# A change to a kernel

A Trainium2 kernel in raw Bass for eight cores. Each change is traced through the code before it is run; then its result is given, and at the end why.

## The inputs

From the reference program:

~~~python
kernel_name = 'mk_seq_preln_d1_jaxref_1024_f81518'
def setup_inputs(seed: int = 0):
    np.random.seed(seed)
    _w = jnp.asarray
    def _L0_attn_setup():
        import jax, jax.numpy as jnp
        import numpy as np
        EPS = 1e-08
        key = jax.random.key(seed)
        k0, k1, k2, k3 = jax.random.split(key, 4)
        B, S, D = (8, 2048, 1024)
        scale = 1.0 / np.sqrt(D)
        x = jax.random.normal(k0, (B, S, D), dtype=jnp.float32)
        Wq = jax.random.normal(k1, (D, D), dtype=jnp.float32) * scale
        Wk = jax.random.normal(k2, (D, D), dtype=jnp.float32) * scale
        Wv = jax.random.normal(k3, (D, D), dtype=jnp.float32) * scale
        return {'x': x, 'Wq': Wq, 'Wk': Wk, 'Wv': Wv}
    _L0_attn_in = _L0_attn_setup()
    def _L0_ffn_setup():
        import jax, jax.numpy as jnp
        import numpy as np
        BLOCK = 16
        _GRID = jnp.array([0.0, 0.5, 1.0, 1.5, 2.0, 3.0, 4.0, 6.0], dtype=jnp.float32)
        _MID = jnp.array([0.25, 0.75, 1.25, 1.75, 2.5, 3.5, 5.0], dtype=jnp.float32)
        def fp4_quant_dequant(x):
            shape = x.shape
            xb = x.reshape(shape[:-1] + (shape[-1] // BLOCK, BLOCK))
            scale = jnp.max(jnp.abs(xb), axis=-1, keepdims=True) / 6.0
            scale = jnp.maximum(scale, jnp.float32(1e-12))
            xn = xb / scale
            idx = jnp.searchsorted(_MID, jnp.abs(xn))
            q = _GRID[idx] * jnp.sign(xn) * scale
            return q.reshape(shape)
        def fp4_linear(x, w):
            xq = fp4_quant_dequant(x)
            wq = fp4_quant_dequant(w)
            return jnp.einsum('bsk,nk->bsn', xq, wq)
        key = jax.random.key(seed)
        k1, k2, k3, k4 = jax.random.split(key, 4)
        H, I = (1024, 2816)
        x = jax.random.normal(k1, (4, 4096, H), dtype=jnp.float32)
        w_gate = jax.random.normal(k2, (I, H), dtype=jnp.float32) * 0.02
        w_up = jax.random.normal(k3, (I, H), dtype=jnp.float32) * 0.02
        w_down = jax.random.normal(k4, (H, I), dtype=jnp.float32) * 0.02
        return {'x': x, 'w_gate': w_gate, 'w_up': w_up, 'w_down': w_down}
    _L0_ffn_in = _L0_ffn_setup()
    _d = {
        "L0_attn_x": _L0_attn_in["x"],
        "L0_attn_Wq": _L0_attn_in["Wq"],
        "L0_attn_Wk": _L0_attn_in["Wk"],
        "L0_attn_Wv": _L0_attn_in["Wv"],
        "L0_ffn_w_gate": _L0_ffn_in["w_gate"],
        "L0_ffn_w_up": _L0_ffn_in["w_up"],
        "L0_ffn_w_down": _L0_ffn_in["w_down"],
    }
    _x0 = _d["L0_attn_x"]
    _d["L0_attn_x"] = jax.random.normal(jax.random.fold_in(jax.random.key(seed), 1), (32, 2048, 1024), dtype=_x0.dtype)
    del _x0
    return _d
~~~

## The kernel

This version passes the check below. Parts that the changes do not touch are left out, as marked.

~~~python
import numpy as np
import ml_dtypes
import contextlib
import concourse.bass as bass
import concourse.mybir as mybir
from concourse.bass_utils import run_bass_kernel_spmd
dt = mybir.dt
F32, F16, I16 = dt.float32, dt.float16, dt.int16
ALU = mybir.AluOpType
ACT = mybir.ActivationFunctionType
AX = mybir.AxisListType
D = 1024
DFF = 2816
NCORES = 8
_c = np.float64(np.pi) / 512.0
PI_HI = float(np.float32(_c))
PI_LO = float(np.float32(_c - np.float64(np.float32(_c))))
SCALE_UP = 16384.0
ACT_CONSTS = [1e-8]
INV_N2 = 2.0 / 1024.0
_CONST_CACHE = {}
def host_consts():
    if _CONST_CACHE:
        return _CONST_CACHE
    e = np.arange(512, dtype=np.int64)
    f = np.concatenate([np.arange(0, 512, 2), np.arange(1, 512, 2)]).astype(np.int64)
    fc = np.concatenate([f, [512]])
    mc = ((256 - np.outer(e, fc) + 512) % 1024) - 512
    ms = ((-np.outer(e, f[1:]) + 512) % 1024) - 512
    mc[mc == -512] = 0
    ms[ms == -512] = 0
    MF = np.concatenate([mc, ms], axis=1).astype(np.int16)
    t = np.arange(128)
    U = ((t[:, None] <= t[None, :]) * (2.0 / 1024.0)).astype(np.float16)
    _CONST_CACHE.update(MF=MF, U=U, IDENT=np.eye(128, dtype=np.float16))
    return _CONST_CACHE
def build(nb, seq):
    NT = nb * (seq // 128)
    NCH = seq // 128
    rows = nb * seq
    nc = bass.Bass("TRN2", target_bir_lowering=False)
    h_x = nc.dram_tensor("x", [rows, D], F32, kind="ExternalInput").ap()
    h_wq = nc.dram_tensor("wq", [D, D], F32, kind="ExternalInput").ap()
    h_wk = nc.dram_tensor("wk", [D, D], F32, kind="ExternalInput").ap()
    h_wv = nc.dram_tensor("wv", [D, D], F32, kind="ExternalInput").ap()
    h_wg = nc.dram_tensor("wg", [DFF, D], F32, kind="ExternalInput").ap()
    h_wu = nc.dram_tensor("wu", [DFF, D], F32, kind="ExternalInput").ap()
    h_wd = nc.dram_tensor("wd", [D, DFF], F32, kind="ExternalInput").ap()
    h_mf = nc.dram_tensor("mf", [D // 2, D], I16, kind="ExternalInput").ap()
    h_u = nc.dram_tensor("u", [128, 128], F16, kind="ExternalInput").ap()
    h_id = nc.dram_tensor("ident", [128, 128], F16, kind="ExternalInput").ap()
    h_out = nc.dram_tensor("out", [rows, D], F32, kind="ExternalOutput").ap()
    h_x2 = nc.dram_tensor("x2spill", [rows, D], F32, kind="Internal").ap()
    h_wuT = nc.dram_tensor("wuT", [128, 8 * DFF], F16, kind="Internal").ap()
    h_wdT = nc.dram_tensor("wdT", [128, 22 * D], F16, kind="Internal").ap()
    es = contextlib.ExitStack()
    SB = lambda n, s, d=F32: es.enter_context(nc.sbuf_tensor(n, s, d))
    SEM = lambda n: es.enter_context(nc.semaphore(n))
    cpool = SB("cpool", [128, len(ACT_CONSTS)])
    for i, v in enumerate(ACT_CONSTS):
        nc.const_aps.register(F32, v, cpool[:, i:i + 1])
    u16 = SB("u16", [128, 128], F16)
    r16 = SB("r16", [128, 128], F16)
    id16 = SB("id16", [128, 128], F16)
    mhalf = SB("mhalf", [128, 1])
    NXA = 7
    NQ = 2
    lsum = [SB(f"lsum_{r}", [128, 1]) for r in range(2)]
    lneg = [SB(f"lneg_{r}", [128, 1]) for r in range(2)]
    lsq = [SB(f"lsq_{r}", [128, 1]) for r in range(2)]
    vtmp = SB("vtmp", [128, 1])
    rsn = SB("rsn", [128, 1])
    nmn = SB("nmn", [128, NXA])
    rp1 = SB("rp1", [128, NXA])
    qbm = SB("qbm", [128, 64])
    qinv = SB("qinv", [128, 64])
    qsd = [SB(f"qsd_{r}", [128, 64]) for r in range(2)]
    st2 = [SB(f"st2_{r}", [128, 12]) for r in range(2)]
    mv2 = [SB(f"mv2_{r}", [128, 2]) for r in range(2)]
    ve2 = [SB(f"ve2_{r}", [128, 1]) for r in range(2)]
    rs2 = [SB(f"rs2_{r}", [128, 1]) for r in range(2)]
    nm2 = [SB(f"nm2_{r}", [128, 1]) for r in range(2)]
    xbm = SB("xbm", [128, 64])
    xsd = SB("xsd", [128, 64])
    xiv = SB("xiv", [128, 64])
    hbm, hsd, hiv = qbm, qsd[0], qinv
    P0, P1, PSD = [es.enter_context(nc.psum_tensor(n, [128, D], F32)) for n in ("ps0", "ps1", "psd")]
    PST = [es.enter_context(nc.psum_tensor(f"pst{i}", [128, D], F16)) for i in range(2)]
    with contextlib.ExitStack() as scope1:
        S1 = lambda n, s, d=F32: scope1.enter_context(nc.sbuf_tensor(n, s, d))
        F16b = S1("f16b", [128, 4 * D], F16)
        We = [S1("we_0", [128, 4 * D], F16)]
        Wo = [S1("wo_0", [128, 4 * D], F16)]
        wf = [S1(f"wf_{i}", [128, 2, D]) for i in range(2)]
        qnp = S1("qnp", [128, D], F16)
    WgT = SB("wgT", [128, 8 * DFF], F16)
    with contextlib.ExitStack() as scopeA:
        SA = lambda n, s, d=F32: scopeA.enter_context(nc.sbuf_tensor(n, s, d))
        G16 = {k: SA(f"g16_{k}", [128, 8 * D], F16) for k in "kqv"}
        A16 = SA("a16", [128, 8 * 512], F16)
        with contextlib.ExitStack() as scopeW:
            wf.append(scopeW.enter_context(nc.sbuf_tensor("wf_2", [128, 2, D], F32)))
        x_last = SA(f"x_{NXA - 1}", [128, D])
        xpad = SA("xpad", [128, D])
        x_sb = [SA(f"x_{i}", [128, D]) for i in range(NXA - 1)] + [x_last]
        xln = [SA(f"xln_{r}", [128, D], F16) for r in range(2)]
        xlnT = [SA(f"xlnT_{r}", [128, 8, 128], F16) for r in range(2)]
        fkq = [SA(f"fkq_{r}", [128, 2, D], F16) for r in range(2)]
        qraw = [SA(f"qraw_{i}", [128, D]) for i in range(2)]
        qn = SA("qn", [128, D], F16)
        q16 = [SA(f"q16_{i}", [128, D], F16) for i in range(2)]
        qT = [SA(f"qT_{i}", [128, 8, 128], F16) for i in range(2)]
        with contextlib.ExitStack() as scopeP:
            SP_ = lambda n, s, d=F32: scopeP.enter_context(nc.sbuf_tensor(n, s, d))
# ... lines 115 to 126 left out
        wT = [SA(f"wT_{r}", [128, 8, 128], F16) for r in range(2)]
    SB2 = SB
    WuT = SB2("wuT_sb", [128, 8 * DFF], F16)
    WdT = SB2("wdT_sb", [128, 22 * D], F16)
    NX = 5
    xr = [SB2(f"xr_{i}", [128, D]) for i in range(1, NX)]
    xr = [SB2("xr_0", [128, D])] + xr
    xf = SB2("xf", [128, D])
    xn = SB2("xn", [128, D], F16)
    xq = [SB2(f"xq_{r}", [128, D], F16) for r in range(2)]
    xqT = [SB2(f"xqT_{r}", [128, 8, 128], F16) for r in range(2)]
    sil = [SB2(f"sil_{i}", [128, 512]) for i in range(3)]
    hf = [SB2(f"hf_{m}", [128, 1024]) for m in range(3)]
    hn = SB2("hn", [128, 1024], F16)
    hq = [SB2(f"hq_{m}", [128, 1024], F16) for m in range(2)]
    hqT = [SB2(f"hqT_{r}", [128, 22, 128], F16) for r in range(2)]
    JCH = [(o, min(512, DFF - o)) for o in range(0, DFF, 512)]
    SEC = [(0, 1024), (1024, 1024), (2048, 768)]
    NJ = len(JCH)
    jobs = [("u", i, 0, D) for i in range(22)] + [("g", i, 0, D) for i in range(22)]
    for i in range(8):
        for off in range(0, DFF, D):
            jobs.append(("d", i, off, min(D, DFF - off)))
    NW = len(jobs)
    h_wsrc = {"g": h_wg, "u": h_wu, "d": h_wd}
    NQST = [sum(1 for j in range(r, NW, 2) if jobs[j][0] != "g") for r in range(2)]
    NPRE = 8
    def jobs_of(i):
        if i < 0:
            return list(range(NPRE))
        if i <= 1:
            return [NPRE, NPRE + 1] if i == 1 else []
        return [NPRE + i] if NPRE + i < NW else []
    PRO = NT - 3
    assert NW - NPRE <= PRO - 1
    s_const, s_u, s_ang, s_sin = map(SEM, ("const", "u", "ang", "sin"))
    s_mf = [SEM(f"mf{i}") for i in range(4)]
    s_wf = [SEM(f"wf{i}") for i in range(3)]
    s_we, s_wo, s_gpe, s_g, s_r16 = map(SEM, ("we", "wo", "gpe", "g", "r16"))
    s_id, s_tr, s_te = map(SEM, ("idl", "tr", "te"))
    s_a = SEM("a")
    s_x = [SEM(f"xld{i}") for i in range(NXA)]
    s_st = [SEM(f"st{i}") for i in range(NXA)]
    s_ls, s_ln, s_lq, s_rs, s_xln = map(SEM, ("ls", "ln", "lq", "rs", "xln"))
    s_k, s_q, s_v, s_cu, s_cr, s_inv = map(SEM, ("k", "q", "v", "cu", "cr", "inv"))
    s_ek, s_eq, s_ev, s_sq, s_ua, s_ch = map(SEM, ("ek", "eq", "ev", "sq", "ua", "ch"))
    s_un, s_z, s_w, s_x2 = map(SEM, ("un", "z", "w", "x2"))
    s_qld = [SEM("qld0"), SEM("qld1")]
    s_qz = SEM("qz")
    s_qs = SEM("qs")
    s_qst = [SEM("qst0"), SEM("qst1")]
    s_wu = [SEM(f"wu{j}") for j in range(NJ)]
    s_wd = [SEM(f"wd{m}") for m in range(3)]
    s_xr = [SEM(f"xr{i}") for i in range(NX)]
    s_bn2, s_rs2, s_xf = map(SEM, ("bn2", "rs2", "xf"))
    s_xqz = SEM("xqz")
    s_gu, s_sil, s_h, s_hqz = map(SEM, ("gu", "sil", "h", "hqz"))
    s_dn, s_res = map(SEM, ("dn", "res"))
    s_out = [SEM(f"out{i}") for i in range(NX)]
    def b3(ap):
        return ap.rearrange("p (b k) -> p b k", k=16)
    def bc(ap, n):
        return ap.unsqueeze(2).broadcast_to((128, n, 16))
    def by_half(ap):
        return ap.rearrange("p (h g f) -> p g h f", h=2, g=2)
    def PSG(n):
        return (P0, P1, PSD)[n % 3]
    def jobs_k(i):
        return {0: [2, 3], 1: [5]}.get(i, [])
    def jobs_q(i):
        return {0: [4], 1: [6]}.get(i, [])
    def jobs_v(i):
        return {1: [7]}.get(i, []) + (jobs_of(i - 1) if i >= 1 else [])
    def flips():
        yield from (("a", ec) for ec in range(4))
        yield from (("j", j) for j in range(2))
        yield from (("x", t) for t in range(2))
        for i in range(NT):
            yield from (("j", j) for j in jobs_k(i))
            if i >= 2:
                yield ("w", i - 2)
            yield from (("j", j) for j in jobs_q(i))
            if 1 <= i and i + 1 < NT:
                yield ("x", i + 1)
            yield from (("j", j) for j in jobs_v(i))
            if i == NT - 1:
                yield ("fx", 0)
# ... lines 214 to 225 left out
    TN = {key: n for n, key in enumerate(flips())}
    def made(key):
        return TN[key] + 1
    def flip(pe, key, src, nblk):
        n = TN[key]
        if n >= 2:
            pe.wait_ge(s_te, n - 1)
        for b in range(nblk):
            mm = pe.transpose(PST[n % 2][:, b * 128:(b + 1) * 128],
                              src[:, b * 128:(b + 1) * 128], id16[:])
        mm.then_inc(s_tr, 1)
    def unflip(s, key, dst, nblk):
        n = TN[key]
        s.wait_ge(s_tr, n + 1)
        s.copy(dst, PST[n % 2][:, 0:nblk * 128].rearrange("p (k n) -> p k n", k=nblk)).then_inc(s_te, 1)
    QZ, QM = 6, 4
    def qnb(j):
        return qnp if j < NPRE and j % 2 == 1 else qn
    def nst(j, r):
        return sum(1 for i in range(r, j, 2) if jobs[i][0] != "g")
    def quant_a(v, src, bm, sd, iv, dst, w, sem, base):
        nbk = w // 16
        v.tensor_reduce(bm[:, 0:nbk], b3(src), AX.X, ALU.max,
                        apply_absolute_value=True).then_inc(sem, 1)
        v.wait_ge(sem, base + 1)
        v.tensor_scalar(sd[:, 0:nbk], bm[:, 0:nbk], SCALE_UP / 6.0, SCALE_UP * 1e-12,
                        ALU.mult, ALU.max).then_inc(sem, 1)
        v.wait_ge(sem, base + 2)
        v.reciprocal(iv[:, 0:nbk], sd[:, 0:nbk]).then_inc(sem, 1)
        v.wait_ge(sem, base + 3)
        v.tensor_tensor(b3(dst), b3(src), bc(iv[:, 0:nbk], nbk), ALU.mult).then_inc(sem, 1)
    def quant_bits(v, n16, sem, base):
        bits = n16.bitcast(I16)
        v.wait_ge(sem, base + 4)
        v.tensor_scalar(bits, bits, 255.0, None, ALU.add).then_inc(sem, 1)
        v.wait_ge(sem, base + 5)
        v.tensor_scalar(bits, bits, -512, None, ALU.bitwise_and).then_inc(sem, 1)
    def quant_b(v, n16, sd, dst, w, sem, base):
        nbk = w // 16
        quant_bits(v, n16, sem, base)
        v.wait_ge(sem, base + 6)
        v.tensor_tensor(b3(dst), b3(n16), bc(sd[:, 0:nbk], nbk), ALU.mult).then_inc(sem, 1)
    def row(t):
        return t * 128
    def xrload(sp, t):
        if t >= NX:
            sp.wait_ge(s_out[t % NX], 16 * (t // NX))
        sp.wait_ge(s_st[t % NXA], 16 * (t // NXA + 1))
        sp.dma_start(xr[t % NX][:], h_x2[row(t):row(t) + 128, :]).then_inc(s_xr[t % NX], 16)
    def wu_load(g, j):
        o, w = JCH[j]
        g.dma_start(WuT[:, 8 * o:8 * (o + w)], h_wuT[:, 8 * o:8 * (o + w)]).then_inc(s_wu[j], 16)
    def wd_load(g):
        for m, (o, w) in enumerate(SEC):
            g0, g1 = o // 128, (o + w) // 128
            g.dma_start(WdT[:, g0 * D:g1 * D], h_wdT[:, g0 * D:g1 * D]).then_inc(s_wd[m], 16)
    def ffn_sync(sp):
        sp.wait_ge(s_un, 2 * NT)
        for t in range(3, NT):
            xrload(sp, t)
        for i in range(NX):
            n = len(range(i, NT, NX))
            if n:
                sp.wait_ge(s_out[i], 16 * n)
    def stats2(g, t):
        r = t % 2
        g.wait_ge(s_bn2, 3 * t + 3)
        if t >= 2:
            g.wait_ge(s_xf, t - 1)
        g.tensor_scalar(ve2[r][:], mv2[r][:, 1:2], 1e-5, None, ALU.add).then_inc(s_rs2, 1)
        g.wait_ge(s_rs2, 3 * t + 1)
        g.tensor_tensor(rs2[r][:], ve2[r][:], mhalf[:], ALU.pow).then_inc(s_rs2, 1)
        g.wait_ge(s_rs2, 3 * t + 2)
        g.tensor_scalar(nm2[r][:], mv2[r][:, 0:1], rs2[r][:], -1.0, ALU.mult,
                        ALU.mult).then_inc(s_rs2, 1)
    def xstore(g, t):
        g.wait_ge(s_x2, 3 * t + 3)
        g.dma_start(h_x2[row(t):row(t) + 128, :], x_sb[t % NXA][:]).then_inc(s_st[t % NXA], 16)
    def ffn_gpsimd(g):
        def store(t):
            g.wait_ge(s_res, t + 1)
            g.dma_start(h_out[row(t):row(t) + 128, :], xr[t % NX][:]).then_inc(s_out[t % NX], 16)
        xstore(g, NT - 1)
        g.wait_ge(s_inv, NT)
        for i in range(NXA):
            g.wait_ge(s_st[i], 16 * len(range(i, NT, NXA)))
        wd_load(g)
        for t in range(NT):
            if t >= 2:
                store(t - 2)
            if t + 2 < NT:
                stats2(g, t + 2)
        store(NT - 2)
        store(NT - 1)
    def xnorm(s, t):
        s.wait_ge(s_rs2, 3 * t + 3)
        if t >= 1:
            s.wait_ge(s_xqz, 7 * (t - 1) + 4)
        else:
            s.wait_ge(s_qs, NW)
        s.activation(xf[:], xr[t % NX][:], ACT.Identity, bias=nm2[t % 2][:],
                     scale=rs2[t % 2][:]).then_inc(s_xf, 1)
    def ev_fx(s, t):
        if t >= 2:
            s.wait_ge(s_gu, NJ * (t - 1))
        elif t == 0:
            for r in range(2):
                s.wait_ge(s_qst[r], 16 * NQST[r])
        unflip(s, ("fx", t), xqT[t % 2][:], 8)
    def ev_w(s, t):
        if t >= 2:
            s.wait_ge(s_inv, t - 1)
        unflip(s, ("w", t), wT[t % 2][:], 8)
    def ffn_scalar(s):
        def silu(t, j):
            o, w = JCH[j]
            n = NJ * t + j
            s.wait_ge(s_gu, n + 1)
            if n >= 3:
                s.wait_ge(s_h, n - 2)
            elif n >= 1:
                s.wait_ge(s_z, 4 * NT - 2)
            s.activation(sil[n % 3][:, 0:w], PSF(n)[:, 0:w], ACT.Silu).then_inc(s_sil, 1)
        def ev_h(t, m):
            o, w = SEC[m]
            if t >= 2:
                s.wait_ge(s_dn, t - 1)
            unflip(s, ("fh", t, m), hqT[t % 2][:, o // 128:(o + w) // 128, :], w // 128)
# ... lines 354 to 385 left out
    def xstats(v, t):
        r = t % 2
        v.wait_ge(s_xr[t % NX], 16 * (t // NX + 1))
        if t >= 2:
            v.wait_ge(s_rs2, 3 * (t - 1))
        v.bn_stats(st2[r][:, 0:6], xr[t % NX][:, 0:512]).then_inc(s_bn2, 1)
        v.bn_stats(st2[r][:, 6:12], xr[t % NX][:, 512:1024]).then_inc(s_bn2, 1)
        v.wait_ge(s_bn2, 3 * t + 2)
        v.bn_aggr(mv2[r][:], st2[r][:]).then_inc(s_bn2, 1)
    def xquant_a(v, t):
        v.wait_ge(s_xf, t + 1)
        if t >= 1:
            v.wait_ge(s_xqz, 7 * t)
        quant_a(v, xf[:], xbm, xsd, xiv, xn[:], D, s_xqz, 7 * t)
    def xquant_b(v, t):
        if t >= 2:
            v.wait_ge(s_tr, made(("fx", t - 2)))
        elif t == 0:
            v.wait_ge(s_te, made(("j", NW - 1)))
        quant_b(v, xn[:], xsd, xq[t % 2][:], D, s_xqz, 7 * t)
    def inv_dst(t):
        return P0 if t == NT - 2 else P1
    def x2(v, t):
        i = t % NXA
        ev, od = inv_dst(t)[:, 0:512], inv_dst(t)[:, 512:1024]
        x = x_sb[i]
        x3 = x[:].rearrange("p (h n) -> p h n", h=2)
        v.wait_ge(s_inv, t + 1)
        v.wait_ge(s_xln, t + 1)
        v.wait_ge(s_rs, 4 * t + 4)
        v.scalar_tensor_tensor(x3, x3, rp1[:, i:i + 1],
                               ev.unsqueeze(1).broadcast_to((128, 2, 512)), ALU.mult,
                               ALU.add).then_inc(s_x2, 1)
        v.wait_ge(s_x2, 3 * t + 1)
        v.scalar_tensor_tensor(x[:, 0:512], x[:, 0:512], nmn[:, i:i + 1], od, ALU.add,
                               ALU.add).then_inc(s_x2, 1)
        v.scalar_tensor_tensor(x[:, 512:1024], x[:, 512:1024], nmn[:, i:i + 1], od, ALU.add,
                               ALU.subtract).then_inc(s_x2, 1)
    def hmul(v, t, j):
        o, w = JCH[j]
        n = NJ * t + j
        m = j // 2
        v.wait_ge(s_sil, n + 1)
        if t >= 1:
            v.wait_ge(s_hqz, 7 * (3 * (t - 1) + m) + 4)
        v.tensor_tensor(hf[m][:, o - 1024 * m:o - 1024 * m + w], sil[n % 3][:, 0:w],
                        PSF(n)[:, 512:512 + w], ALU.mult).then_inc(s_h, 1)
    def ffn_vector(v):
        def hquant_a(t, m):
            o, w = SEC[m]
            n = 3 * t + m
            v.wait_ge(s_h, NJ * t + 2 * m + 2)
            if n >= 1:
                v.wait_ge(s_hqz, 7 * n)
            quant_a(v, hf[m][:, 0:w], hbm, hsd, hiv, hn[:, 0:w], w, s_hqz, 7 * n)
        def hquant_b(t, m):
            o, w = SEC[m]
            n = 3 * t + m
            if n >= 2:
                t2, m2 = divmod(n - 2, 3)
                v.wait_ge(s_tr, made(("fh", t2, m2)))
            quant_b(v, hn[:, 0:w], hsd, hq[n % 2][:, 0:w], w, s_hqz, 7 * n)
        def tail(t):
            v.wait_ge(s_dn, t + 1)
            v.tensor_tensor(xr[t % NX][:], xr[t % NX][:], PSN(t)[:], ALU.add).then_inc(s_res, 1)
        hquant_a(0, 0)
        x2(v, NT - 1)
# ... lines 453 to 486 left out
    def PSU(u):
        return (P0, PSD, P1)[u % 3]
    def PSF(n):
        t, j = divmod(n, NJ)
        return (P0, P1, PSD, P0, PSD, P1)[j] if t == 0 else PSU(7 * (t - 1) + j)
    def PSN(t):
        return PSU(7 * t + 6) if t < NT - 1 else PSU(7 * (NT - 1))
    def pair_free(pe, u):
        t, j = divmod(u - 3, 7)
        if u < 3:
            pe.wait_ge(s_h, 4 + u)
        elif j < 6:
            pe.wait_ge(s_h, NJ * (t + 1) + j + 1)
        else:
            pe.wait_ge(s_res, t + 1)
    def gu(pe, t, j):
# ... lines 503 to 505 left out
        if j == 0:
            pe.wait_ge(s_te, made(("fx", t)))
        if t == 0:
            pe.wait_ge(s_wu[j], 16)
# ... lines 510 to 527 left out
    def ffn_tensor(pe):
        def down(t):
            r = t % 2
            pe.wait_ge(s_te, made(("fh", t, 2)))
            if t == 0:
                for m in range(3):
# ... lines 534 to 541 left out
        def fx(t):
            pe.wait_ge(s_xqz, 7 * t + 7)
            flip(pe, ("fx", t), xq[t % 2], 8)
        def fh(t, m):
            n = 3 * t + m
            pe.wait_ge(s_hqz, 7 * n + 7)
            flip(pe, ("fh", t, m), hq[n % 2], SEC[m][1] // 128)
# ... lines 549 to 573 left out
    def sync(sp):
        def xload(t):
            i = t % NXA
            if t >= NXA:
                sp.wait_ge(s_st[i], 16 * (t // NXA))
            sp.dma_start(x_sb[i][:], h_x[row(t):row(t) + 128, :]).then_inc(s_x[i], 16)
        def qload(j):
            m, i, off, wid = jobs[j]
            if j >= 2:
                sp.wait_ge(s_qz, QZ * (j - 2) + QM)
            sp.dma_start(qraw[j % 2][:, 0:wid],
                         h_wsrc[m][i * 128:(i + 1) * 128, off:off + wid]).then_inc(s_qld[j % 2], 16)
        def qstore(j):
            m, i, off, wid = jobs[j]
            r = j % 2
            if m == "g":
                return
            sp.wait_ge(s_te, made(("j", j)))
            if m == "u":
                o, w = JCH[i * 128 // 512]
# ... lines 594 to 602 left out
        def wload(i):
            ki, c = divmod(i, 4)
            if i >= 3:
                sp.wait_ge(s_wo, i - 2)
            src = (h_wk, h_wq, h_wv)[ki].rearrange("(h e) d -> e h d", h=2)
            sp.dma_start(wf[i % 3][:], src[c * 128:(c + 1) * 128, :, :]).then_inc(s_wf[i % 3], 16)
# ... lines 609 to 619 left out
        xload(3)
        qload(4)
        qload(5)
        qstore(0)
        qload(6)
        qstore(1)
        qload(7)
        for j in range(2, 5):
            qstore(j)
        prev = []
        for i in range(NT + 1):
            if 1 <= i and i + 3 < NT:
                xload(i + 3)
            if i == 0:
                qload(NPRE)
                qstore(5)
                qload(NPRE + 1)
                qstore(6)
            if i == 1:
                qstore(7)
            cur = jobs_of(i)
            for j in prev:
                qstore(j)
            if i == PRO - 1:
                for r in range(2):
                    sp.wait_ge(s_qst[r], 16 * NQST[r])
                xrload(sp, 0)
            if i == NT - 1:
                sp.wait_ge(s_tr, made(("x", NT - 1)))
                xrload(sp, 1)
            if i == NT:
                sp.wait_ge(s_v, NT)
                xrload(sp, 2)
            for j in cur:
                if j + 2 < NW:
                    qload(j + 2)
            prev = cur
        ffn_sync(sp)
    def gpsimd(g):
        for i, cv in enumerate(ACT_CONSTS):
            g.memset(cpool[:, i:i + 1], cv).then_inc(s_const, 1)
        g.memset(mhalf[:], -0.5).then_inc(s_const, 1)
        g.wait_ge(s_const, len(ACT_CONSTS) + 1)
        def ln_mean(t):
            r = t % 2
            g.wait_ge(s_ls, t + 1)
            if t >= 2:
                g.wait_ge(s_rs, 4 * (t - 1))
            g.tensor_scalar(lneg[r][:], lsum[r][:], -1.0 / D, None, ALU.mult).then_inc(s_ln, 1)
        def ln_scale(t):
            i = t % NXA
            r = t % 2
            g.wait_ge(s_lq, t + 1)
            if t >= 1:
                g.wait_ge(s_xln, t)
                g.wait_ge(s_rs, 4 * t)
            g.tensor_scalar(vtmp[:], lsq[r][:], 1.0 / D, 1e-5, ALU.mult, ALU.add).then_inc(s_rs, 1)
            g.wait_ge(s_rs, 4 * t + 1)
            g.tensor_tensor(rsn[:], vtmp[:], mhalf[:], ALU.pow).then_inc(s_rs, 1)
            g.wait_ge(s_rs, 4 * t + 2)
            g.wait_ge(s_ln, t + 1)
            g.tensor_tensor(nmn[:, i:i + 1], lneg[r][:], rsn[:], ALU.mult).then_inc(s_rs, 1)
            g.tensor_scalar(rp1[:, i:i + 1], rsn[:], 1.0, None, ALU.add).then_inc(s_rs, 1)
        def usum(t):
            g.wait_ge(s_sq, t + 1)
            g.tensor_tensor(uu[:, :, 1:512], uu[:, :, 1:512], uu[:, :, 513:1024],
                            ALU.add).then_inc(s_ua, 1)
        def wq_scale(j):
            m, i, off, wid = jobs[j]
            nbk = wid // 16
            g.wait_ge(s_qz, QZ * j + QZ)
            if j >= 2:
                g.wait_ge(s_tr, made(("j", j - 2)))
            g.tensor_tensor(b3(q16[j % 2][:, 0:wid]), b3(qnb(j)[:, 0:wid]),
                            bc(qsd[j % 2][:, 0:nbk], nbk), ALU.mult).then_inc(s_qs, 1)
        def normx(t):
            g.wait_ge(s_rs, 4 * t + 3)
            g.tensor_scalar(xln[t % 2][:], x_sb[t % NXA][:], rsn[:],
                            nmn[:, t % NXA:t % NXA + 1], ALU.mult, ALU.add).then_inc(s_xln, 1)
        for t in range(2):
            ln_mean(t)
            ln_scale(t)
            normx(t)
        for j in range(5):
            wq_scale(j)
        for i in range(NT + 2):
            if i >= 3:
                xstore(g, i - 3)
            if i + 2 < NT:
                ln_mean(i + 2)
            if i == NT - 1:
                stats2(g, 1)
                g.wait_ge(s_k, NT)
                wu_load(g, 0)
                wu_load(g, 1)
                g.wait_ge(s_q, NT)
                wu_load(g, 2)
                wu_load(g, 3)
            if i < NT:
                usum(i)
            if i + 2 < NT:
                ln_scale(i + 2)
                normx(i + 2)
            if i == 0:
                for j in range(5, NPRE):
                    wq_scale(j)
            for j in jobs_of(i):
                wq_scale(j)
            if i == PRO:
                stats2(g, 0)
            if i == NT:
                g.wait_ge(s_v, NT)
                wu_load(g, 4)
                wu_load(g, 5)
        ffn_gpsimd(g)
    def scalar(s):
        def lnsum(t):
            r = t % 2
            s.wait_ge(s_x[t % NXA], 16 * (t // NXA + 1))
            if t >= 2:
                s.wait_ge(s_tr, made(("x", t - 2)))
                s.wait_ge(s_ln, t - 1)
            s.activation(xln[r][:], x_sb[t % NXA][:], ACT.Identity,
                         accum_out=lsum[r][:]).then_inc(s_ls, 1)
        def lnsq(t):
            r = t % 2
            s.wait_ge(s_ln, t + 1)
            s.wait_ge(s_ls, t + 1)
            if t >= 2:
                s.wait_ge(s_rs, 4 * (t - 1))
            s.activation(xln[r][:], x_sb[t % NXA][:], ACT.Square, bias=lneg[r][:],
                         accum_out=lsq[r][:]).then_inc(s_lq, 1)
        def evac_g(n):
            s.wait_ge(s_gpe, n + 1)
            kn, dc = "kqv"[n // 8], n % 8
            s.copy(by_half(G16[kn][:, dc * D:(dc + 1) * D]),
                   PSG(n)[:].rearrange("p (g h f) -> p g h f", g=2, h=2)).then_inc(s_g, 1)
        def ev_j(j):
            m, i, off, wid = jobs[j]
            r = j % 2
            if m == "g":
                dst = WgT[:].rearrange("p (k n) -> p k n", k=8)[:, :, i * 128:(i + 1) * 128]
            else:
                if nst(j, r) > 0:
                    s.wait_ge(s_qst[r], 16 * nst(j, r))
                dst = qT[r][:, 0:wid // 128, :]
            unflip(s, ("j", j), dst, wid // 128)
        for ec in range(4):
            s.dma_start(mfs[ec][:], h_mf[ec * 128:(ec + 1) * 128, :]).then_inc(s_mf[ec], 16)
        s.wait_ge(s_const, len(ACT_CONSTS) + 1)
        for ec in range(4):
            s.wait_ge(s_ang, 2 * ec + 2)
            s.activation(F16b[:, ec * D:(ec + 1) * D], angb[ec % 2][:], ACT.Sin).then_inc(s_sin, 1)
        for n in range(24):
            evac_g(n)
            if n == 19:
                ev_j(0)
            if n == 21:
                ev_j(1)
            if n == 11:
                lnsum(0)
            if n == 12:
                lnsq(0)
            if n == 13:
                lnsum(1)
            if n == 14:
                lnsq(1)
            if n == 7:
                for ec in range(4):
                    unflip(s, ("a", ec), A16[:].rearrange("p (k n) -> p k n", k=8)
                           [:, :, ec * 128:(ec + 1) * 128], 8)
        s.wait_ge(s_g, 24)
        def ev_x(t):
            if t >= 2:
                s.wait_ge(s_v, t - 1)
            unflip(s, ("x", t), xlnT[t % 2][:], 8)
        ev_x(0)
        ev_x(1)
        for i in range(NT):
            r = i % 2
            s.wait_ge(s_k, i + 1)
            if i >= 2:
                s.wait_ge(s_un, 2 * (i - 1))
            s.copy(fkq[r][:, 0, :], P0[:]).then_inc(s_ek, 1)
            for j in jobs_k(i):
                ev_j(j)
            if i >= 2:
                ev_w(s, i - 2)
            if i + 2 < NT:
                lnsum(i + 2)
            if i == NT - 1:
                xnorm(s, 1)
            s.wait_ge(s_q, i + 1)
            s.copy(fkq[r][:, 1, :], P1[:]).then_inc(s_eq, 1)
            for j in jobs_q(i):
                ev_j(j)
            if 1 <= i and i + 1 < NT:
                ev_x(i + 1)
            s.wait_ge(s_ek, i + 1)
            s.wait_ge(s_eq, i + 1)
            if i >= 1:
                s.wait_ge(s_ch, 4 * i)
            s.activation(uu[:], fkq[r][:], ACT.Square).then_inc(s_sq, 1)
            if i + 2 < NT:
                lnsq(i + 2)
            s.wait_ge(s_v, i + 1)
            if i >= 2:
                s.wait_ge(s_z, 4 * (i - 1))
            s.copy(fv[r][:], P0[:]).then_inc(s_ev, 1)
            if i == NT - 1:
                ev_fx(s, 0)
            u = uu[:, :, 0:513]
            s.wait_ge(s_ua, i + 1)
            s.activation(u, u, ACT.Ln).then_inc(s_ch, 1)
            s.wait_ge(s_ch, 4 * i + 1)
            s.activation(u, u, ACT.Exp, scale=0.5).then_inc(s_ch, 1)
            s.wait_ge(s_ch, 4 * i + 2)
            s.activation(u, u, ACT.Ln, bias=1e-8, scale=1.0).then_inc(s_ch, 1)
            s.wait_ge(s_ch, 4 * i + 3)
            if i >= 1:
                s.wait_ge(s_un, 2 * i)
            s.activation(nn[:, :, 0:513], u, ACT.Exp, scale=-1.0).then_inc(s_ch, 1)
            for j in jobs_v(i):
                ev_j(j)
            if i == PRO:
                xnorm(s, 0)
        ffn_scalar(s)
    def vector(v):
        def wfold(i):
            ki, c = divmod(i, 4)
            r = ki % 2
            v.wait_ge(s_wf[i % 3], 16 * (i // 3 + 1))
            if ki == 2:
                v.wait_ge(s_gpe, 8)
            v.tensor_tensor(We[r][:, c * D:(c + 1) * D], wf[i % 3][:, 0, :], wf[i % 3][:, 1, :],
                            ALU.add).then_inc(s_we, 1)
            v.tensor_tensor(Wo[r][:, c * D:(c + 1) * D], wf[i % 3][:, 0, :], wf[i % 3][:, 1, :],
                            ALU.subtract).then_inc(s_wo, 1)
        v.wait_ge(s_u, 16)
        v.tensor_scalar(r16[:], u16[:], -1.0, INV_N2, ALU.mult, ALU.add).then_inc(s_r16, 1)
        for ec in range(4):
            r = ec % 2
            v.wait_ge(s_mf[ec], 16)
            if ec >= 2:
                v.wait_ge(s_sin, ec - 1)
            v.tensor_scalar(angb[r][:], mfs[ec][:], PI_HI, None, ALU.mult).then_inc(s_ang, 1)
            v.wait_ge(s_ang, 2 * ec + 1)
            v.scalar_tensor_tensor(angb[r][:], mfs[ec][:], PI_LO, angb[r][:], ALU.mult,
                                   ALU.add).then_inc(s_ang, 1)
            wfold(ec)
        def wq_a(j):
            m, i, off, wid = jobs[j]
            nbk = wid // 16
            src, sd, iv, dst = qraw[j % 2][:, 0:wid], qsd[j % 2], qinv, qnb(j)[:, 0:wid]
            v.wait_ge(s_qld[j % 2], 16 * (j // 2 + 1))
            if j >= 1:
                v.wait_ge(s_qz, QZ * j)
            if j >= NPRE:
                v.wait_ge(s_qs, j)
            elif j >= 2:
                v.wait_ge(s_qs, j - 1)
            v.tensor_reduce(qbm[:, 0:nbk], b3(src), AX.X, ALU.max,
                            apply_absolute_value=True).then_inc(s_qz, 1)
            v.wait_ge(s_qz, QZ * j + 1)
            v.tensor_scalar(sd[:, 0:nbk], qbm[:, 0:nbk], SCALE_UP / 6.0, SCALE_UP * 1e-12,
                            ALU.mult, ALU.max).then_inc(s_qz, 1)
            v.wait_ge(s_qz, QZ * j + 2)
            v.reciprocal(iv[:, 0:nbk], sd[:, 0:nbk]).then_inc(s_qz, 1)
            v.wait_ge(s_qz, QZ * j + 3)
            v.tensor_tensor(b3(dst), b3(src), bc(iv[:, 0:nbk], nbk), ALU.mult).then_inc(s_qz, 1)
        def wq_b(j):
            m, i, off, wid = jobs[j]
            bits = qnb(j)[:, 0:wid].bitcast(I16)
            v.wait_ge(s_qz, QZ * j + QM)
            v.tensor_scalar(bits, bits, 255.0, None, ALU.add).then_inc(s_qz, 1)
            v.wait_ge(s_qz, QZ * j + QM + 1)
            v.tensor_scalar(bits, bits, -512, None, ALU.bitwise_and).then_inc(s_qz, 1)
        for i in range(4, 12):
            wfold(i)
        v.wait_ge(s_te, made(("a", 3)))
        A3 = A16[:].rearrange("p (k n) -> p k n", k=8)
        v.tensor_scalar(A3[0:1, 0:8:4, :], A3[0:1, 0:8:4, :], 0.5, None, ALU.mult).then_inc(s_a, 1)
        for j in range(NPRE):
            wq_a(j)
            wq_b(j)
        def unit(t):
            r = t % 2
            v.wait_ge(s_ch, 4 * t + 4)
            if t >= 2:
                v.wait_ge(s_w, 4 * (t - 1))
            v.tensor_tensor(kq[r][:, :, 0:513], fkq[r][:, :, 0:513], nn[:, :, 0:513],
                            ALU.mult).then_inc(s_un, 1)
            v.tensor_tensor(kq[r][:, :, 513:1024], fkq[r][:, :, 513:1024], nn[:, :, 1:512],
                            ALU.mult).then_inc(s_un, 1)
        def half2(ap):
            return ap.rearrange("p (h f) -> p h f", h=2)
        def zmul(t):
            r = t % 2
            k_, f_, z_ = kq[r][:, 0, :], fv[r][:], z_s[r]
            v.wait_ge(s_ev, t + 1)
            v.wait_ge(s_un, 2 * t + 2)
            if t >= 1:
                v.wait_ge(s_z, 4 * t)
            if t >= 2:
                if (t - 2) % NCH == NCH - 1:
                    v.wait_ge(s_cu, t - 1)
                else:
                    v.wait_ge(s_cr, (t - 2) - (t - 2) // NCH + 1)
            v.tensor_tensor(z_[:], k_, f_, ALU.mult).then_inc(s_z, 1)
            v.tensor_tensor(half2(zx[:]), half2(k_), half2(f_)[:, ::-1, :], ALU.mult).then_inc(s_z, 1)
            v.wait_ge(s_z, 4 * t + 1)
            v.tensor_tensor(z_[:, 1:512], z_[:, 1:512], z_[:, 513:1024], ALU.subtract).then_inc(s_z, 1)
            v.wait_ge(s_z, 4 * t + 3)
            v.tensor_tensor(z_[:, 513:1024], zx[:, 1:512], zx[:, 513:1024], ALU.add).then_inc(s_z, 1)
        def wmul(t):
            r = t % 2
            q_, w_ = kq[r][:, 1, :], w_s[r]
            v.wait_ge(s_cu, t + 1)
            if t >= 1:
                v.wait_ge(s_w, 4 * t)
            if t >= 2:
                v.wait_ge(s_tr, made(("w", t - 2)))
            v.tensor_tensor(w_[:], PSD[:], q_, ALU.mult).then_inc(s_w, 1)
            v.tensor_tensor(half2(wx[:]), half2(PSD[:])[:, ::-1, :], half2(q_), ALU.mult).then_inc(s_w, 1)
            v.wait_ge(s_w, 4 * t + 1)
            v.tensor_tensor(w_[:, 1:512], w_[:, 1:512], w_[:, 513:1024], ALU.add).then_inc(s_w, 1)
            v.wait_ge(s_w, 4 * t + 3)
            v.tensor_tensor(w_[:, 513:1024], wx[:, 1:512], wx[:, 513:1024],
                            ALU.subtract).then_inc(s_w, 1)
        for i in range(NT):
            if i >= 1:
                unit(i - 1)
                zmul(i - 1)
            for j in jobs_of(i):
                wq_a(j)
                wq_b(j)
            if i == PRO + 1:
                xquant_a(v, 0)
            if i == NT - 1:
                xquant_a(v, 1)
            if i >= 1:
                wmul(i - 1)
            if i >= 2:
                x2(v, i - 2)
            if i == PRO:
                xstats(v, 0)
            if i == PRO + 1:
                xquant_b(v, 0)
                xstats(v, 1)
        unit(NT - 1)
        zmul(NT - 1)
        hmul(v, 0, 0)
        wmul(NT - 1)
        hmul(v, 0, 1)
        x2(v, NT - 2)
        hmul(v, 0, 2)
        xquant_b(v, 1)
        ffn_vector(v)
    def tensor(pe):
        def fold(ki, c, dc, dst):
            we, wo = We[ki % 2], Wo[ki % 2]
            table = by_half(F16b[:, c * D:(c + 1) * D])
            pe.matmul(dst[:, 0:512], we[:, c * D + dc * 128:c * D + (dc + 1) * 128],
                      table[:, 0], start=(c == 0), stop=(c == 3))
            return pe.matmul(dst[:, 512:1024], wo[:, c * D + dc * 128:c * D + (dc + 1) * 128],
                             table[:, 1], start=(c == 0), stop=(c == 3))
        def fj(j):
            pe.wait_ge(s_qs, j + 1)
            flip(pe, ("j", j), q16[j % 2], jobs[j][3] // 128)
        for ki in range(2):
            for dc in range(8):
                n = 8 * ki + dc
                if n >= 3:
                    pe.wait_ge(s_g, n - 2)
                for c in range(4):
                    if dc == 0:
                        pe.wait_ge(s_wo, 4 * ki + c + 1)
                        if ki == 0:
                            pe.wait_ge(s_sin, c + 1)
                    mm = fold(ki, c, dc, PSG(n))
# ... lines 1000 to 1022 left out
        def fx_row(t):
            pe.wait_ge(s_xln, t + 1)
            flip(pe, ("x", t), xln[t % 2], 8)
        def fw(t):
            pe.wait_ge(s_w, 4 * t + 4)
            flip(pe, ("w", t), w_s[t % 2], 8)
        def proj(t, kn, dst, sem):
            r = t % 2
            for kk in range(8):
                for hh in range(2):
                    mm = pe.matmul(
                        dst[:, hh * 512:(hh + 1) * 512], xlnT[r][:, kk, :],
                        G16[kn][:, kk * D + hh * 512: kk * D + (hh + 1) * 512],
                        start=(kk == 0), stop=(kk == 7))
            mm.then_inc(sem, 1)
# ... lines 1038 to 1050 left out
        def cum(t):
            c = t % NCH
            r = t % 2
            pe.wait_ge(s_z, 4 * t + 4)
            if c == 0 and t >= 1:
                pe.wait_ge(s_w, 4 * t - 2)
            for hh in range(2):
                mm = pe.matmul(PSD[:, hh * 512:(hh + 1) * 512], u16[:],
                               z_s[r][:, hh * 512:(hh + 1) * 512],
                               start=(c == 0), stop=True, skip_group_check=True)
            mm.then_inc(s_cu, 1)
        def carry(t):
            c = t % NCH
            r = t % 2
            if c == NCH - 1:
                return
            pe.wait_ge(s_w, 4 * t + 2)
            for hh in range(2):
                mm = pe.matmul(PSD[:, hh * 512:(hh + 1) * 512], r16[:],
                               z_s[r][:, hh * 512:(hh + 1) * 512],
                               start=False, stop=True, skip_group_check=True)
            mm.then_inc(s_cr, 1)
        def inverse(t):
            r = t % 2
            pe.wait_ge(s_te, made(("w", t)))
            dst = inv_dst(t)
            for hh, blocks in enumerate(((0, 1, 4, 5), (2, 3, 6, 7))):
                for kk in blocks:
                    mm = pe.matmul(dst[:, hh * 512:(hh + 1) * 512], wT[r][:, kk, :],
                                   A16[:, kk * 512:(kk + 1) * 512],
                                   start=(kk == blocks[0]), stop=(kk == blocks[3]))
            mm.then_inc(s_inv, 1)
# ... lines 1083 to 1087 left out
        for i in range(NT):
            pe.wait_ge(s_te, made(("x", i)))
            if i >= 1:
                pe.wait_ge(s_ev, i)
# ... lines 1092 to 1098 left out
            for j in jobs_q(i):
                fj(j)
            if 1 <= i and i + 1 < NT:
                fx_row(i + 1)
            pe.wait_ge(s_ek, i + 1)
# ... lines 1104 to 1136 left out
def kernel(L0_attn_x, L0_attn_Wq, L0_attn_Wk, L0_attn_Wv,
           L0_ffn_w_gate, L0_ffn_w_up, L0_ffn_w_down):
    x = np.ascontiguousarray(np.asarray(L0_attn_x, dtype=np.float32))
    B, S, _ = x.shape
# ... lines 1141 to 1163 left out
~~~

## The check

Each version is built for the chip and then run in the instruction-level simulator with its race detector on. The run must end, and the outputs must be finite and agree with the reference within bounds. A version can fail by a data race, a semaphore race, a deadlock, NaN or inf, wrong values, a read of memory that it has not written, or a refusal by the build. The simulator fills memory that was never written with NaN and refuses most reads of bytes that still belong to an earlier tile.

## Change 1, to the kernel above

~~~diff
--- before.py
+++ after.py
@@ -65,9 +65,8 @@
     mhalf = SB("mhalf", [128, 1])
     NXA = 7
     NQ = 2
-    lsum = [SB(f"lsum_{r}", [128, 1]) for r in range(2)]
-    lneg = [SB(f"lneg_{r}", [128, 1]) for r in range(2)]
-    lsq = [SB(f"lsq_{r}", [128, 1]) for r in range(2)]
+    stats = SB("stats", [128, 12])
+    mv = SB("mv", [128, 2])
     vtmp = SB("vtmp", [128, 1])
     rsn = SB("rsn", [128, 1])
     nmn = SB("nmn", [128, NXA])
@@ -167,7 +166,7 @@
     s_a = SEM("a")
     s_x = [SEM(f"xld{i}") for i in range(NXA)]
     s_st = [SEM(f"st{i}") for i in range(NXA)]
-    s_ls, s_ln, s_lq, s_rs, s_xln = map(SEM, ("ls", "ln", "lq", "rs", "xln"))
+    s_bn, s_rs, s_xln = map(SEM, ("bn", "rs", "xln"))
     s_k, s_q, s_v, s_cu, s_cr, s_inv = map(SEM, ("k", "q", "v", "cu", "cr", "inv"))
     s_ek, s_eq, s_ev, s_sq, s_ua, s_ch = map(SEM, ("ek", "eq", "ev", "sq", "ua", "ch"))
     s_un, s_z, s_w, s_x2 = map(SEM, ("un", "z", "w", "x2"))
@@ -660,25 +659,18 @@
             g.memset(cpool[:, i:i + 1], cv).then_inc(s_const, 1)
         g.memset(mhalf[:], -0.5).then_inc(s_const, 1)
         g.wait_ge(s_const, len(ACT_CONSTS) + 1)
-        def ln_mean(t):
-            r = t % 2
-            g.wait_ge(s_ls, t + 1)
-            if t >= 2:
-                g.wait_ge(s_rs, 4 * (t - 1))
-            g.tensor_scalar(lneg[r][:], lsum[r][:], -1.0 / D, None, ALU.mult).then_inc(s_ln, 1)
         def ln_scale(t):
             i = t % NXA
-            r = t % 2
-            g.wait_ge(s_lq, t + 1)
+            g.wait_ge(s_bn, 3 * t + 3)
             if t >= 1:
                 g.wait_ge(s_xln, t)
                 g.wait_ge(s_rs, 4 * t)
-            g.tensor_scalar(vtmp[:], lsq[r][:], 1.0 / D, 1e-5, ALU.mult, ALU.add).then_inc(s_rs, 1)
+            g.tensor_scalar(vtmp[:], mv[:, 1:2], 1e-5, None, ALU.add).then_inc(s_rs, 1)
             g.wait_ge(s_rs, 4 * t + 1)
             g.tensor_tensor(rsn[:], vtmp[:], mhalf[:], ALU.pow).then_inc(s_rs, 1)
             g.wait_ge(s_rs, 4 * t + 2)
-            g.wait_ge(s_ln, t + 1)
-            g.tensor_tensor(nmn[:, i:i + 1], lneg[r][:], rsn[:], ALU.mult).then_inc(s_rs, 1)
+            g.tensor_scalar(nmn[:, i:i + 1], mv[:, 0:1], rsn[:], -1.0, ALU.mult,
+                            ALU.mult).then_inc(s_rs, 1)
             g.tensor_scalar(rp1[:, i:i + 1], rsn[:], 1.0, None, ALU.add).then_inc(s_rs, 1)
         def usum(t):
             g.wait_ge(s_sq, t + 1)
@@ -694,10 +686,11 @@
                             bc(qsd[j % 2][:, 0:nbk], nbk), ALU.mult).then_inc(s_qs, 1)
         def normx(t):
             g.wait_ge(s_rs, 4 * t + 3)
+            if t >= 2:
+                g.wait_ge(s_tr, made(("x", t - 2)))
             g.tensor_scalar(xln[t % 2][:], x_sb[t % NXA][:], rsn[:],
                             nmn[:, t % NXA:t % NXA + 1], ALU.mult, ALU.add).then_inc(s_xln, 1)
         for t in range(2):
-            ln_mean(t)
             ln_scale(t)
             normx(t)
         for j in range(5):
@@ -705,8 +698,6 @@
         for i in range(NT + 2):
             if i >= 3:
                 xstore(g, i - 3)
-            if i + 2 < NT:
-                ln_mean(i + 2)
             if i == NT - 1:
                 stats2(g, 1)
                 g.wait_ge(s_k, NT)
@@ -733,22 +724,6 @@
                 wu_load(g, 5)
         ffn_gpsimd(g)
     def scalar(s):
-        def lnsum(t):
-            r = t % 2
-            s.wait_ge(s_x[t % NXA], 16 * (t // NXA + 1))
-            if t >= 2:
-                s.wait_ge(s_tr, made(("x", t - 2)))
-                s.wait_ge(s_ln, t - 1)
-            s.activation(xln[r][:], x_sb[t % NXA][:], ACT.Identity,
-                         accum_out=lsum[r][:]).then_inc(s_ls, 1)
-        def lnsq(t):
-            r = t % 2
-            s.wait_ge(s_ln, t + 1)
-            s.wait_ge(s_ls, t + 1)
-            if t >= 2:
-                s.wait_ge(s_rs, 4 * (t - 1))
-            s.activation(xln[r][:], x_sb[t % NXA][:], ACT.Square, bias=lneg[r][:],
-                         accum_out=lsq[r][:]).then_inc(s_lq, 1)
         def evac_g(n):
             s.wait_ge(s_gpe, n + 1)
             kn, dc = "kqv"[n // 8], n % 8
@@ -776,14 +751,6 @@
                 ev_j(0)
             if n == 21:
                 ev_j(1)
-            if n == 11:
-                lnsum(0)
-            if n == 12:
-                lnsq(0)
-            if n == 13:
-                lnsum(1)
-            if n == 14:
-                lnsq(1)
             if n == 7:
                 for ec in range(4):
                     unflip(s, ("a", ec), A16[:].rearrange("p (k n) -> p k n", k=8)
@@ -805,8 +772,6 @@
                 ev_j(j)
             if i >= 2:
                 ev_w(s, i - 2)
-            if i + 2 < NT:
-                lnsum(i + 2)
             if i == NT - 1:
                 xnorm(s, 1)
             s.wait_ge(s_q, i + 1)
@@ -820,8 +785,6 @@
             if i >= 1:
                 s.wait_ge(s_ch, 4 * i)
             s.activation(uu[:], fkq[r][:], ACT.Square).then_inc(s_sq, 1)
-            if i + 2 < NT:
-                lnsq(i + 2)
             s.wait_ge(s_v, i + 1)
             if i >= 2:
                 s.wait_ge(s_z, 4 * (i - 1))
@@ -894,8 +857,21 @@
             v.tensor_scalar(bits, bits, 255.0, None, ALU.add).then_inc(s_qz, 1)
             v.wait_ge(s_qz, QZ * j + QM + 1)
             v.tensor_scalar(bits, bits, -512, None, ALU.bitwise_and).then_inc(s_qz, 1)
+        def lnstat(t):
+            i = t % NXA
+            v.wait_ge(s_x[i], 16 * (t // NXA + 1))
+            if t >= 1:
+                v.wait_ge(s_rs, 4 * t)
+            v.bn_stats(stats[:, 0:6], x_sb[i][:, 0:512]).then_inc(s_bn, 1)
+            v.bn_stats(stats[:, 6:12], x_sb[i][:, 512:1024]).then_inc(s_bn, 1)
+            v.wait_ge(s_bn, 3 * t + 2)
+            v.bn_aggr(mv[:], stats[:]).then_inc(s_bn, 1)
         for i in range(4, 12):
             wfold(i)
+            if i == 8:
+                lnstat(0)
+            if i == 10:
+                lnstat(1)
         v.wait_ge(s_te, made(("a", 3)))
         A3 = A16[:].rearrange("p (k n) -> p k n", k=8)
         v.tensor_scalar(A3[0:1, 0:8:4, :], A3[0:1, 0:8:4, :], 0.5, None, ALU.mult).then_inc(s_a, 1)
@@ -953,6 +929,8 @@
             for j in jobs_of(i):
                 wq_a(j)
                 wq_b(j)
+            if i + 2 < NT:
+                lnstat(i + 2)
             if i == PRO + 1:
                 xquant_a(v, 0)
             if i == NT - 1:
~~~

### Trace

1. The diff, hunk by hunk.
- Buffers: `lsum`, `lneg` and `lsq` (two [128,1] slots each) go; single-slot `stats` [128,12] and `mv` [128,2] come.
- Semaphores: `s_ls`, `s_ln`, `s_lq` go; `s_bn` comes.
- GpSimd: `ln_mean` and its calls go. `ln_scale(t)` waits `s_bn` at 3t+3, reads `mv`, and forms `nmn` with a `tensor_scalar`. `normx(t)` gains a wait on `s_tr` for flip ("x", t-2).
- ScalarE: `lnsum`, `lnsq` and their calls go, in the `evac_g` loop (n = 11 to 14) and in the main loop.
- VectorE: `lnstat(t)` comes, called after `wfold(8)` (t=0), after `wfold(10)` (t=1), and in the main loop as `lnstat(i + 2)` after the jobs.

2. Operands and arithmetic. `bn_stats` takes 512 fp32 from `x_sb` into six columns, twice, and `bn_aggr` turns twelve columns into a mean and a variance. `xstats` uses the same forms with the same widths, and `stats2` reads `mv2` columns 0 and 1 as mean and variance, as `ln_scale` now does. `nmn` becomes mean times `rsn` times -1, the old value. All operands lie in SBUF, so GpSimd may read them. The space change is a few dozen bytes per partition.

3. Do `stats` and `mv` hold with one slot? `lnstat(t)` for t >= 1 runs `v.wait_ge(s_rs, 4 * t)`. Four increments per tile come from `ln_scale`, so 4t means that every GpSimd read of `mv` for tile t-1 has finished. Those reads waited `s_bn` 3t, so `bn_aggr(t-1)` had also finished reading `stats`. Within a tile, `v.wait_ge(s_bn, 3 * t + 2)` orders both `bn_stats` writes before `bn_aggr`. This orders the same-engine read after write by a semaphore, which the Trainium skill's VectorE page says the drain alone does not do. No race on these bytes.

4. Does `xln` lose its guard? `lnsum` held `s.wait_ge(s_tr, made(("x", t - 2)))` before its write. The new `normx` carries that wait, and it is now the only writer. The tile in `x_sb` is present because `s_bn` 3t+3 follows `v.wait_ge(s_x[i], ...)`. The later write by `x2(t)` waits `s_xln` t+1 and `s_rs` 4t+4, after both reads. The columns of `nmn` and `rp1` repeat after seven tiles; the load of tile t waits the store of tile t-7, which waits `s_x2`. These orders hold.

5. The startup on VectorE. `wfold(8)` waits `s_gpe` 8, then `lnstat(0)` needs the load of tile 0, and `lnstat(1)` needs tile 1 and `s_rs` 4. The issue order of the first loads lies in lines that are left out, so it stays open. GpSimd reaches `ln_scale(0)` straight after its memsets, so `s_rs` 4 follows `lnstat(0)`. After `lnstat(1)`, `s_bn` stands at 6.

6. Can `lnstat(2)` be reached? It sits in the main loop at i=0, and the vector queue first runs
`for j in range(NPRE): wq_a(j); wq_b(j)` with NPRE = 8. The waits in `wq_a` for j below 8 are `elif j >= 2: v.wait_ge(s_qs, j - 1)`:
- j=2 needs 1, j=3 needs 2, j=4 needs 3, j=5 needs 4;
- j=6 needs 5;
- j=7 needs 6.
Each `wq_scale(j)` adds one to `s_qs`, and no other printed instruction increments it. So `wq_a(7)` needs six, that is `wq_scale(0)` to `wq_scale(5)`.

7. Where is `wq_scale(5)` issued on GpSimd? Before its loop, the queue holds `for j in range(5): wq_scale(j)`, which gives `s_qs` = 5. Then at i=0, in order: no `xstore`; `usum(0)`; `if i + 2 < NT: ln_scale(i + 2); normx(i + 2)`; and only afterwards `if i == 0: for j in range(5, NPRE): wq_scale(j)`. So `ln_scale(2)` stands in front of `wq_scale(5)`.

8. What does `ln_scale(2)` wait for? `g.wait_ge(s_bn, 3 * t + 3)` at t=2 is `s_bn` >= 9. The value is 6 until `lnstat(2)` runs. `lnstat(2)` is behind `wq_a(7)` on the vector queue, and `wq_a(7)` waits `s_qs` >= 6, which is behind `ln_scale(2)` on the GpSimd queue. The cycle is:
- VectorE stopped at `wq_a(7)` with `s_qs` = 5;
- GpSimd stopped at `ln_scale(2)` with `s_bn` = 6 (or earlier, in `usum(0)`, with the same outcome).
Each engine takes its instruction stream in order, so neither wait can be passed over.

9. Could another path release it? `s_bn` is incremented only in `lnstat`, on VectorE. `vector` and `gpsimd` are both printed in full around these lines. The input x has sequences of 2048 rows, so NT is at least 16 and `i + 2 < NT` holds at i=0. In the earlier version `ln_scale(2)` waited `s_lq`, raised on ScalarE by `lnsq(2)` after the first `Square`; ScalarE did not need `wq_a(7)` for that. Moving the statistics to VectorE behind the eight preloaded jobs is what makes `wq_a(7)` and `ln_scale(2)` depend on each other.

10. The remaining places, in a steady iteration i=5. `lnstat(7)` waits `s_rs` 28, from `ln_scale(6)` in GpSimd iteration 4, which needs `lnstat(6)` from vector iteration 4. The load of tile 7 needs the store of tile 0, issued in GpSimd iteration 3. `normx(7)` waits flip ("x", 5), made in TensorE iteration 4. No cycle there. At the end, `xr[1]` takes over the bytes of `xln` only after `s_tr` for ("x", NT-1), which covers the last `normx` through `s_xln`.

11. Weighing. Buffer reuse, arithmetic and the steady state hold; the first-load order cannot be seen. The wait cycle at i=0 depends on no timing: `wq_a(7)` and `ln_scale(2)` each stand before the instruction that the other needs. No earlier certain fault was found. The forecast is a deadlock in the startup, before the main loop's first tile statistics.

Verdict before the run: it deadlocks (chance of passing: 2 in 100).

### Result

The version deadlocked.

~~~text
DeadlockException: Deadlock detected!
simulate(): machine quiescent with 5 timeline(s) still parked — deadlock:
  Core 0: DVE waits for PL, PL waits for DVE.
  Core 0: DVE is stuck at I-6681 (EventSemaphore, just before kernel.py:844): qs (Sem156) is 5 and must be >= 6. PL I-667 (TensorTensor, kernel.py:685) would add 1, but comes 14 instructions after I-653, where PL is stuck; 62 more instructions would add to it.
  Core 0: PL is stuck at I-653 (EventSemaphore, just before kernel.py:668): bn (Sem134) is 6 and must be >= 9. DVE I-6695 (BNStats, kernel.py:865) would add 1, but comes 14 instructions after I-6681, where DVE is stuck; 185 more instructions would add to it.
  Core 0: ACT is stuck at I-2543 (EventSemaphore, just before kernel.py:239): tr (Sem117) is 11 and must be >= 12. PE I-15984 (Matmult, kernel.py:233) would add 1, but comes 9 instructions after I-15975, where PE is stuck; 444 more instructions would add to it.
  Core 0: SP is stuck at I-99 (EventSemaphore, just before kernel.py:599): te (Sem118) is 11 and must be >= 12. ACT I-2544 (TensorCopy, kernel.py:239) would add 1, but comes 1 instruction after I-2543, where ACT is stuck; 444 more instructions would add to it.
  Core 0: PE is stuck at I-15975 (EventSemaphore, just before kernel.py:233): qs (Sem156) is 5 and must be >= 6. PL I-667 (TensorTensor, kernel.py:685) would add 1, but comes 14 instructions after I-653, where PL is stuck; 62 more instructions would add to it.
~~~

## Trying a fix

Steps 6 to 8 found this cycle: DVE needs `s_qs` 6 and PL needs `s_bn` 9. The same slip recurs at i=1: `wq_a(9)` waits `s_qs` 9, but `wq_scale(8)` follows `ln_scale(3)`, which needs `lnstat(3)`, placed behind `wq_a(9)`. Moving the scaling jobs before `ln_scale(i + 2)` cures both.

~~~diff
--- before.py
+++ after.py
@@ -709,7 +709,4 @@
             if i < NT:
                 usum(i)
-            if i + 2 < NT:
-                ln_scale(i + 2)
-                normx(i + 2)
             if i == 0:
                 for j in range(5, NPRE):
@@ -717,4 +714,7 @@
             for j in jobs_of(i):
                 wq_scale(j)
+            if i + 2 < NT:
+                ln_scale(i + 2)
+                normx(i + 2)
             if i == PRO:
                 stats2(g, 0)
~~~

`wq_scale(5)` no longer stands behind `ln_scale(2)`, nor `wq_scale(8)` behind `ln_scale(3)`. The new risk is that a moved job needs the later `normx`. `wq_scale(7)` needs flip ("j", 5), before ("x", 2); `wq_scale(9)` needs ("j", 7), which needs only `normx(2)` from the previous iteration. From i=2 the counts come from earlier iterations. No buffer or count changes. Left-out TensorE waits remain a small risk. Chance of passing: 90 in 100.

The patched version passed the check.

The run confirms that the reordered GpSimd queue completes and its outputs agree; it ran both moves together, so neither is proven alone, and the patched version was not run on a chip. The patch cures the cycles by reordering instructions, adds no wait and keeps the statistics on VectorE. It gives up issuing `ln_scale(i + 2)` and `normx(i + 2)` ahead of that iteration's scaling jobs. `lnstat` in VectorE's queue is another place to mend.

The forecast's "`wq_scale(9)` needs ("j", 7), which needs only `normx(2)`" is too narrow: `fj(7)` also waits `s_qs` 8, from `wq_scale(7)`, and `wq_scale(9)` itself waits `s_qz` for job 9. Those come from earlier in GpSimd's queue and from VectorE, whose `wq_a(9)` needs `wq_scale(8)`, so the order holds. The forecast's "From i=2 the counts come from earlier iterations" is too wide: at i=2 `wq_scale(10)` waits `s_qz` 66 and flip ("j", 8), which VectorE and TensorE give in their own iteration 2. Neither printed producer needs `ln_scale(4)` or `normx(4)`, and the run confirms that no cycle forms.

## Why change 1 failed

Two in-order queues that feed each other deadlock when each stops at a wait whose increment stands, in the other queue, behind the wait where that one stops. The rule comes from the code and the message. Before the change, `lnsum` and `lnsq` on ScalarE fed the same `ln_scale` order, off VectorE's queue. Of the jobs, only `ev_j(0)` to `ev_j(4)` stood ahead of `lnsq(2)` there, and they need no more than `wq_scale(4)`, which GpSimd issues before its loop. A chip would likely hang too: the Trainium skill's page "Debugging Trainium Hangs" names unsatisfiable semaphore waits as a cause.

The trace in hindsight. The forecast before the run was right, and steps 6 to 8 decided it. Step 8's aside "(or earlier, in `usum(0)`, with the same outcome)" is false: `usum(0)` needs only `s_sq` 1, which ScalarE's first `Square` gives, and the message shows GpSimd past it, at `bn`. Step 10 samples i=5, and its counts hold, but its sample skips i=1, where the second cycle lies; the patched version removes that one too. Step 10's "`xr[1]` takes over the bytes of `xln`" is a guess about layout, as left-out lines stand between. Step 5's doubt about load order is settled for tiles 0 and 1: `bn` reached 6.

To carry over. When a change moves a producer to another engine's in-order queue, list the waits ahead of it there and check that none needs something its own consumer's queue issues later; test each start-up iteration with extra jobs, not one steady trip.
